# A change to a kernel

A Trainium2 kernel in raw Bass. Each change is traced through the code before it is run; then its result is given, and at the end why.

## The inputs

The reference program's inputs, by name, type and shape:

~~~text
L0_attn_a_x: float32 [8, 1024, 128]
L0_attn_a_Wqkv: float32 [384, 128]
L0_attn_a_bqkv: float32 [384]
L0_attn_a_gq: float32 [128]
L0_attn_a_gk: float32 [128]
L0_attn_a_Wout: float32 [128, 128]
L0_attn_a_bout: float32 [128]
L0_attn_a_gout: float32 [128]
L0_attn_b_time_decay: float32 [128]
L0_attn_b_time_first: float32 [128]
L0_attn_b_time_mix_k: float32 [1, 1, 128]
L0_attn_b_time_mix_v: float32 [1, 1, 128]
L0_attn_b_time_mix_r: float32 [1, 1, 128]
L0_attn_b_Wk: float32 [128, 128]
L0_attn_b_Wv: float32 [128, 128]
L0_attn_b_Wr: float32 [128, 128]
L0_attn_b_Wo: float32 [128, 128]
L0_ffn_Wr: float32 [8, 128]
L0_ffn_br: float32 [8]
L0_ffn_Wl1: float32 [8, 128, 512]
L0_ffn_bl1: float32 [8, 512]
L0_ffn_Wl2: float32 [8, 256, 128]
L0_ffn_bl2: float32 [8, 128]
L0_ffn_biases_N: float32 [8]
~~~

## The kernel

This version passes the check below. Parts that the changes do not touch are left out, as marked.

~~~python
from contextlib import ExitStack
import concourse.bass as bass
from concourse import mybir
F32 = mybir.dt.float32
F32R = mybir.dt.float32r
BF16 = mybir.dt.bfloat16
I32 = mybir.dt.int32
U32 = mybir.dt.uint32
ALU = mybir.AluOpType
ACT = mybir.ActivationFunctionType
AX = mybir.AxisListType
P = 128
BATCH, SEQ, D = 8, 1024, 128
TOKENS = BATCH * SEQ
TPC = 4
CHUNK = TPC * P
HALVES = SEQ // CHUNK
CHUNKS = TOKENS // CHUNK
TILES = TOKENS // P
HEADS, DH = 16, 8
NE, TOPK, HID = 8, 2, 256
HCH = HID // P
ROW_W = D + 2
NO_RESULT = TOKENS * TOPK
XPARTS = 2
XROWS = XPARTS * P
REGION = TOKENS + XROWS
STEP = 12
XTILES = -(-(TOKENS * TOPK // XROWS + NE - 1) // STEP) * STEP
SLOTS = 6
LOADED = XTILES
TILES_RUN = TOKENS * TOPK // XROWS + NE - 1
ROUNDS = XTILES // STEP
FINAL = TILES_RUN - (ROUNDS - 1) * STEP
WSLOTS = 4
GSLOTS = 3
# ... lines 37 to 43 stand in the diff
B_ALL = B_OUT + D
K_ID, K_TRI, K_BLOCK = 0, P, 2 * P
K_HEAD = 3 * P
K_IOTA = K_HEAD + HEADS
K_REGION = K_IOTA + NE
K_PART = K_REGION + NE
K_TILE = K_PART + 1
K_TOKEN = K_TILE + LOADED
K_ALL = K_TOKEN + TILES
GROUPS = BATCH * NE
V_DECAY, V_FIRST, V_MIXK, V_MIXV, V_MIXR = range(5)
def program(nc, x, cosine, sine, consts, w_qkv, w_out, g_qk, g_qk_swapped, g_out, bias_cols, w_router,
            router_rows, w_up, w_down, up_bias, down_bias, channel, w_k, w_v, w_r, w_o, out):
    with ExitStack() as ctx:
        def sb(name, shape, dt=F32):
            return ctx.enter_context(nc.sbuf_tensor(name, shape, dt))
        def sem(name):
            return ctx.enter_context(nc.semaphore(name))
        def sem2(name):
            return [sem(f"{name}{c}") for c in range(HALVES)]
        def dram(name, shape, dt=F32):
            return nc.dram_tensor(name, shape, dt).ap()
        x1_dram = dram("x1_dram", [TOKENS, D])
        x3_dram = dram("x3_dram", [TOKENS, D])
        queue_dram = dram("queue_dram", [NE * REGION, ROW_W])
        result_dram = dram("result_dram", [NO_RESULT + P + SLOTS, D])
        split_dram = dram("split_dram", [3, B_ALL], BF16)
        k_sb = sb("k_sb", [P, K_ALL])
        wqkv_sb = sb("wqkv_sb", [P, 3 * D])
        wout_sb = sb("wout_sb", [P, D])
        wrouter_sb = sb("wrouter_sb", [P, NE])
        up_bias_sb = sb("up_bias_sb", [P, NE * 2 * HCH])
        down_bias_sb = sb("down_bias_sb", [P, NE * D])
        rows_sb = sb("rows_sb", [P, 2 * NE])
        wdown_sb = sb("wdown_sb", [P, NE * HCH * D])
        gqk_sb = sb("gqk_sb", [P, 2 * D])
# ... lines 80 to 103 left out
        spacer = sb("spacer", [P, SPACERS, SPACER_W])
# ... lines 105 to 109 left out
        xres = halves("xres", [P, TPC, D])
        hmix = halves("hmix", [P, TPC, D])
        hffn = [halves(f"hffn{s}_", [P, TPC, ROW_W]) for s in range(2)]
# ... lines 113 to 116 left out
        shift2 = halves("shift2_", [P, TPC])
        stats2 = halves("stats2_", [P, TPC, 6])
        moment2 = halves("moment2_", [P, TPC, 2])
        rstd2 = halves("rstd2_", [P, TPC])
# ... lines 121 to 240 left out
        scale_ready, scale2_ready = sem2("scale_ready"), sem2("scale2_ready")
        var2_ready, rstd2_ready, h2_ready, h2_turned, h2t_ready = (
            sem2("var2_ready"), sem2("rstd2_ready"), sem2("h2_ready"), sem2("h2_turned"), sem2("h2t_ready"))
        score_ready, member_ready, rank_ready = sem("score_ready"), sem("member_ready"), sem("rank_ready")
        place_ready = sem("place_ready")
        queued = [sem2(f"queued{s}_") for s in range(2)]
# ... lines 247 to 259 left out
        gates_ready, gate_taken, weighted, first_added, xsum_ready = (
            sem("gates_ready"), sem("gate_taken"), sem2("weighted"), sem2("first_added"), sem2("xsum_ready"))
# ... lines 262 to 272 left out
        FIRST, SECOND = 0, 1
        PLACE_STEPS = 3
        SCATTERS = 16 * TPC * TOPK
        def queued_by(batches):
            return batches * SCATTERS + 16
# ... lines 278 to 304 left out
        def _(sp):
# ... lines 306 to 319 left out
            def store(c, m, dst, row):
                sp.wait_ge(xres_ready[c], m)
                sp.dma_start(rows(dst, row * HALVES + c), xres[c][:]).then_inc(x_stored[c], 16)
# ... lines 323 to 328 left out
            def experts(f):
                tails(f)
                for c in range(HALVES):
                    for s in range(2):
                        sp.wait_ge(queued[s][c], queued_by((f + 1) * BATCH // 2))
# ... lines 334 to 346 left out
                if f == FIRST:
                    with sp.Fori(0, LAST) as n:
# ... lines 349 to 407 left out
            with sp.Fori(1, BATCH - 1) as m:
# ... lines 409 to 417 left out
            experts(FIRST)
# ... lines 419 to 422 left out
            with sp.Fori(1, BATCH - 2) as b:
# ... lines 424 to 429 left out
            experts(SECOND)
# ... lines 431 to 433 left out
        def _(pool):
            def space(at, count):
                slot = at % SPACERS
# ... lines 437 to 440 left out
                if slot == SPACERS - 1 or at == count - 1:
                    clear.then_inc(spaced, 1)
            def scatter(m, s, spread=True):
                pool.wait_ge(place_ready, m)
                pool.sem_inc(place_taken, 1)
                for c in range(HALVES):
                    for j in range(TPC):
                        for k in range(TOPK):
                            at = (c * TPC + j) * TOPK + k
                            nc.gpsimd.indirect_dma_start(
                                queue_dram, bass.IndirectOffsetOnAxis(ap=place_i[s][:, at:at + 1], axis=0),
                                hffn[s][c][:, j, :], None).then_inc(queued[s][c], 16)
                            if spread:
                                space(at, BT * TOPK)
            def experts(f):
# ... lines 456 to 463 left out
                with pool.Fori(0, LAST) as n:
# ... lines 465 to 475 left out
            for c in range(HALVES):
                for s in range(2):
                    pool.dma_start(queue_dram[bass.ds((2 * s + c + 1) * REGION - 1, 1), :], tail_rows[0:1, :]).then_inc(queued[s][c], 16)
            for i in range(SLOTS):
                pool.dma_start(result_dram[bass.ds(NO_RESULT + P + i, 1), :], tail_rows[0:1, 0:D]).then_inc(y_stored[i], 16)
            nc.gpsimd.memset(spacer[:, SPACERS - 1, :], 0.0).then_inc(spaced, 1)
            with pool.Fori(0, 2) as n:
# ... lines 483 to 488 left out
            experts(FIRST)
            def combine(c, b, s):
                pool.wait_ge(x_loaded[c], b * 16 + 16 * BATCH)
                pool.wait_ge(weighted[c], b)
# ... lines 493 to 503 left out
            with pool.Fori(0, 2) as n:
# ... lines 505 to 511 left out
            experts(SECOND)
        @block.scalar
        def _(act):
# ... lines 515 to 524 left out
                nc.scalar.activation(rstd[c][:], moment[c][:, :, 1], ACT.Abs_reciprocal_sqrt, bias=ln_eps[:, 0:1]).then_inc(ready[c], 1)
            def normalise(c, ready, count, src, rstd, shift, dst, normed):
                act.wait_ge(ready[c], count)
                for j in range(TPC):
                    last = nc.scalar.activation(dst[c][:, j, 0:D], src[c][:, j, :], ACT.Identity, bias=shift[c][:, j:j + 1], scale=rstd[c][:, j:j + 1])
                last.then_inc(normed[c], 1)
            def copy_turned(c, m, done, src, dst, ready):
                act.wait_ge(done[c], m)
                nc.scalar.activation(dst, src, ACT.Copy).then_inc(ready[c], 1)
            def empty_qkv(m, tiles):
                for tile in tiles:
                    c, j = divmod(tile, TPC)
                    act.wait_ge(qkv_done, m * BT + (tile + 1 - BT))
                    nc.scalar.activation(qkv[c][:, j, 0:3 * D], ps_qkv[j % 2][:, 0:3 * D], ACT.Copy).then_inc(qkv_taken, 1)
            def norms(c, m):
                act.wait_ge(qkv_taken, m * BT + ((c + 1) * TPC - BT))
                for half in range(2):
                    for j in range(TPC):
                        last = nc.scalar.activation(squares[:, half, j, :], qkv[c][:, j, half * D:(half + 1) * D], ACT.Square,
                                                    accum_out=sumsq[c][:, half, j:j + 1])
                settle(last)
                nc.scalar.activation(qk_rstd[c][:], sumsq[c][:], ACT.Abs_reciprocal_sqrt, bias=rms_eps[:, 0:1], scale=1.0 / D).then_inc(qkrstd_ready[c], 1)
            def out_norms(c, m):
                act.wait_ge(out_ready[c], m)
                for j in range(TPC):
                    last = nc.scalar.activation(out_squares[:, j, :], tiles4(ps_half[c])[:, j, :], ACT.Square,
                                                accum_out=out_sum[c][:, j:j + 1])
                settle(last)
                nc.scalar.activation(out_rstd[c][:], out_sum[c][:], ACT.Abs_reciprocal_sqrt, bias=rms_eps[:, 0:1], scale=1.0 / D).then_inc(outrstd_ready[c], 1)
            def scale_relu(c, m, between=lambda: None):
                act.wait_ge(rotated_ready[c], m)
                act.wait_ge(qkrstd_ready[c], m)
                for half, dst, ready in ((1, kf[c], kf_ready[c]), (0, qf[c], qf_ready[c])):
                    for j in range(TPC):
                        last = nc.scalar.activation(dst[:, j, :], rotated[c][:, j, half * D:(half + 1) * D], ACT.Relu,
                                                    scale=qk_rstd[c][:, half, j:j + 1])
# ... lines 561 to 567 stand in the diff
                        for c in both:
                            inverse_deviations(c, ahead, var_ready, moment, rstd, rstd_ready)
                begin()
                if turned is not None:
                    scale_relu(0, turned)
                if done is not None:
                    for c in both:
                        copy_turned(c, done, attn_turned, ps_half[c], attn_t[c][:], attnt_ready)
                if turned is not None:
                    copy_turned(0, turned, qf_turned, ps_turn[0], qf_t[0][:], qft_ready)
                    scale_relu(1, turned, deviations_ahead)
                else:
                    deviations_ahead()
                if done is not None:
                    for c in both:
                        out_norms(c, done)
                if turned is not None:
                    copy_turned(1, turned, qf_turned, ps_turn[1], qf_t[1][:], qft_ready)
                if ahead is not None:
                    for c in both:
                        copy_turned(c, ahead, h_turned, ps_turn[c], hmix_t[c][:], ht_ready)
                    empty_qkv(ahead, range(0, 2))
# ... lines 590 to 595 stand in the diff
                    for c in both:
                        copy_turned(c, done, h2_turned, ps_half[c], hffn_t[c][:], h2t_ready)
                if ahead is not None:
                    for c in both:
                        norms(c, ahead)
            def plan(f):
                if f == FIRST:
                    act.wait_ge(weights_in, 16 * len(WEIGHTS))
                    nc.scalar.activation(exp_decay[:], ch_sb[:, V_DECAY:V_DECAY + 1], ACT.Exp)
                act.wait_ge(gate_in, f + 1)
                nc.scalar.activation(small_a, small_a, ACT.Exp).then_inc(gate_exp, 1)
            def take_gates(m):
                nc.scalar.activation(gate[:].rearrange("p (j k) -> p j k", k=TOPK),
                                     gate_all[:, bass.ds(m * BT - BT, BT), :], ACT.Copy).then_inc(gate_taken, 1)
                act.wait_ge(gate_taken, m)
            def weigh(c, m):
                act.wait_ge(results_in[c], m * 16)
                for at in range(TPC * TOPK):
# ... lines 614 to 619 stand in the diff
                    act.wait_ge(up_ready, done(f, t))
                    for h in range(HCH):
                        last = nc.scalar.activation(gated[i % GSLOTS][:, h, :], ps_up[i % 2][:, h, :], ACT.Silu, bias=tile_bias[i % STEP][:, h:h + 1])
                    last.then_inc(silu_ready, 1)
                def empty_x(t, i):
                    act.wait_ge(xtile_turned, done(f, t))
                    nc.scalar.activation(xt[i % 2][:], ps_xt[i % 2], ACT.Copy).then_inc(xt_ready, 1)
                def weights(i, e):
                    nc.scalar.dma_start(tile_up[i % WSLOTS][:], w_up[:, bass.ds(e * (2 * HID), 2 * HID)]).then_inc(tile_up_in[i % WSLOTS], 16)
                def steps(n, left):
                    first = n * STEP
                    e = read(mybir.EngineType.Activation, tile_expert[0:1, bass.ds(first + 2 + WSLOTS, min(STEP, left - 2 - WSLOTS))], NE - 1)
                    for i in range(min(STEP, left)):
                        if i + 2 < left:
                            silu_up(first + i + 2, i + 2)
                        if i + 2 + WSLOTS < left:
                            weights(i + 2 + WSLOTS, e[i])
                        if i + 4 < left:
                            empty_x(first + i + 4, i + 4)
                        if left == FINAL and f == FIRST:
                            if i == 1:
                                act.wait_ge(gates_ready, 1)
                                take_gates(1)
                            if i in (1, 2):
                                weigh(i - 1, 1)
                            if i == 6:
                                act.wait_ge(weighted[HALVES - 1], 1)
                                take_gates(2)
                            if i in (6, 7):
                                weigh(i - 6, 2)
                            if i == 7:
                                act.wait_ge(weighted[HALVES - 1], 2)
                act.wait_ge(table_ready, f + 1)
                e = read(mybir.EngineType.Activation, tile_expert[0:1, 0:2 + WSLOTS], NE - 1)
                for t in range(WSLOTS):
# ... lines 655 to 658 left out
                    silu_up(t, t)
                    weights(t + WSLOTS, e[t + WSLOTS])
                    empty_x(t + 2, t + 2)
                with act.Fori(0, LAST) as n:
                    steps(n, 2 * STEP)
                steps(LAST, FINAL)
            def normalise_in(b, s):
                for c in range(HALVES):
                    inverse_deviations(c, b + BATCH, var_ready, moment, rstd, rstd_ready)
                for c in range(HALVES):
                    normalise(c, scale_ready, b, xsum[s], rstd, shift, hmix, h_ready)
            def sequence(c, b):
                act.wait_ge(h_turned[c], b + BATCH)
                nc.scalar.activation(hseq[:, 1 + c * CHUNK:1 + (c + 1) * CHUNK], ps_turn3, ACT.Copy).then_inc(ht_ready[c], 1)
            def clamp_past(b):
                act.wait_ge(gap_ready, b)
                nc.scalar.activation(expo[:, 2, :], gap, ACT.Relu, bias=neg_w[:, 0:1])
                nc.scalar.activation(expo[:, 3, :], gap, ACT.Relu, bias=w_sb[:, 0:1], scale=-1.0).then_inc(clamped, 1)
            def exponentials(b):
                act.wait_ge(clamped, b * 2 - 1)
                nc.scalar.activation(expo[:, 2:4, :], expo[:, 2:4, :], ACT.Exp, scale=-1.0).then_inc(past_ex, 1)
                nc.scalar.activation(expo[:, 0, :], gap, ACT.Relu, bias=ch_sb[:, V_FIRST:V_FIRST + 1])
                nc.scalar.activation(expo[:, 1, :], gap, ACT.Relu, bias=neg_first[:, 0:1], scale=-1.0).then_inc(clamped, 1)
                act.wait_ge(clamped, b * 2)
                nc.scalar.activation(expo[:, 0:2, :], expo[:, 0:2, :], ACT.Exp, scale=-1.0).then_inc(now_ex, 1)
                act.wait_ge(r_ready, b)
                nc.scalar.activation(e_r, ps_r, ACT.Exp, scale=-1.0).then_inc(er_ready, 1)
            def invert(b):
                act.wait_ge(den_ready, b)
                for c in range(HALVES):
                    part = y_den[:, c * CHUNK:(c + 1) * CHUNK]
                    nc.scalar.activation(part, part, ACT.Abs_reciprocal_sqrt).then_inc(root_ready, 1)
                for c in range(HALVES):
                    part = y_den[:, c * CHUNK:(c + 1) * CHUNK]
                    act.wait_ge(root_ready, b * HALVES + (c + 1 - HALVES))
                    nc.scalar.activation(part, part, ACT.Square).then_inc(inverted, 1)
            def normalise_routed(c, b, s, before):
                act.wait_ge(queued[s][c], queued_by(before))
                normalise(c, scale2_ready, b, xres, rstd2, shift2, hffn[s], h2_ready)
            def route(b, s, before, between):
                for c in range(HALVES):
                    between(c)
                    normalise_routed(c, b, s, before)
                for c in range(HALVES):
                    copy_turned(c, b + BATCH, h2_turned, ps_half[c], hffn_t[c][:], h2t_ready)
            def deviations_routed(b):
                for c in range(HALVES):
                    inverse_deviations(c, b + BATCH, var2_ready, moment2, rstd2, rstd2_ready)
            def mixing(b, s, before, routed=True, ahead=True, weighed=True):
                def next_sequence(c):
                    if ahead:
                        sequence(c, b + 1)
                if routed:
                    deviations_routed(b - 1)
                if ahead:
                    normalise_in(b + 1, 1 - s)
                if routed:
                    route(b - 1, 1 - s, before, next_sequence)
                else:
                    for c in range(HALVES):
# ... lines 719 to 743 stand in the diff
            for c in range(HALVES):
                sequence(c, 1)
            clamp_past(1)
            exponentials(1)
            mixing(1, 1, None, routed=False)
            with act.Fori(0, 2) as n:
                mixing(n * 2 + 2, 0, n + BATCH // 2)
                mixing(n * 2 + 3, 1, n + BATCH // 2)
            mixing(6, 0, 6)
            mixing(7, 1, 6, weighed=False)
            mixing(8, 0, 7, ahead=False, weighed=False)
            deviations_routed(8)
            route(8, 0, 7, lambda c: None)
            plan(SECOND)
            experts(SECOND)
        @block.tensor
        def _(pe):
            def turn(dst, src):
                for j in range(TPC):
                    last = nc.tensor.transpose(dst[:, j * P:(j + 1) * P], src[:, j, 0:D], ident)
                return last
            def bias(dst, column, width, stop):
                return nc.tensor.matmul(dst, ones_bf[:], bias_rows[:, bass.ds(column, width)], start=False, stop=stop)
            def read_state(m):
                pe.wait_ge(state_ready, m)
                for c in range(HALVES):
                    pe.wait_ge(qft_ready[c], m)
                    for j in range(TPC):
                        q = qf_t[c][:, j * P:(j + 1) * P]
                        nc.tensor.matmul(tiles4(ps_half[c])[:, j, :], q, state[:, 0:D], start=True, stop=True)
                        last = nc.tensor.matmul(ps_den[c][:, j, :], q, state[:, D:RES_W], start=True, stop=True)
                last.then_inc(res_ready, 1)
            def project_qkv(m):
                for tile in range(BT):
                    c, j = divmod(tile, TPC)
# ... lines 779 to 799 left out
            def turn_for_router(c, m, s):
                pe.wait_ge(h2_ready[c], m)
                turn(ps_half[c], hffn[s][c]).then_inc(h2_turned[c], 1)
# ... lines 803 to 817 left out
            def attention(done, turned, ahead, s=0):
                both = range(HALVES)
                def take_keys(c):
                    keys_values(c, turned)
                    pe.wait_ge(qf_ready[c], turned)
                    turn(ps_turn[c], qf[c]).then_inc(qf_turned[c], 1)
                if done is not None:
                    for c in both:
                        pe.wait_ge(attn_ready[c], done)
                        turn(ps_half[c], attn[c]).then_inc(attn_turned[c], 1)
                if turned is not None:
                    take_keys(0)
                if done is not None:
                    for c in both:
                        project_out(c, done)
                if turned is not None:
                    take_keys(1)
                if ahead is not None:
                    for c in both:
                        pe.wait_ge(h_ready[c], ahead)
                        if turned is not None:
                            pe.wait_ge(qft_ready[c], turned)
                        turn(ps_turn[c], hmix[c]).then_inc(h_turned[c], 1)
                    project_qkv(ahead)
                if done is not None:
                    for c in both:
                        turn_for_router(c, done, s)
                    scores(done)
                if turned is not None:
                    read_state(turned)
                if done is not None:
                    ranks(done)
# ... lines 850 to 859 left out
            def experts(f):
# ... lines 861 to 900 left out
                with pe.Fori(0, LAST) as n:
# ... lines 902 to 918 left out
            def mixing(b, s, routed=True, ahead=True):
                both = range(HALVES)
                if ahead:
# ... lines 922 to 926 left out
                if ahead:
# ... lines 928 to 931 left out
                for c in both:
# ... lines 933 to 935 left out
                for c in both:
# ... lines 937 to 941 left out
                if ahead:
# ... lines 943 to 945 left out
                if ahead:
                    project(ps_v, 1, (1,)).then_inc(v_ready, 1)
                    for c in both:
# ... lines 949 to 959 left out
            attention(None, 1, 2)
            with pe.Fori(0, BATCH // 2 - 1) as n:
                attention(n * 2 + 1, n * 2 + 2, n * 2 + 3, 1)
                attention(n * 2 + 2, n * 2 + 3, n * 2 + 4, 0)
            attention(BATCH - 1, BATCH, None, 1)
            attention(BATCH, None, None, 0)
            plan(FIRST)
            experts(FIRST)
# ... lines 968 to 970 left out
            pe.wait_ge(ytile_ready, done(FIRST, TILES_RUN - 1) + YTILE_FIRST)
# ... lines 972 to 974 left out
            with pe.Fori(0, 2) as n:
# ... lines 976 to 979 left out
            mixing(8, 0, ahead=False)
# ... lines 981 to 984 left out
            plan(SECOND)
            experts(SECOND)
        @block.vector
        def _(dve):
# ... lines 989 to 999 left out
                need(mark(ins))
            dve.wait_ge(bias_in, 16)
            settle(nc.vector.tensor_copy(bias_parts[:, 0, :], bias_sb[:]))
            settle(nc.vector.tensor_tensor(bias_left[:], bias_sb[:], bias_parts[:, 0, :], ALU.subtract))
            settle(nc.vector.tensor_copy(bias_parts[:, 1, :], bias_left[:]))
            settle(nc.vector.tensor_tensor(bias_left[:], bias_left[:], bias_parts[:, 1, :], ALU.subtract))
            nc.vector.tensor_copy(bias_parts[:, 2, :], bias_left[:]).then_inc(split_done, 1)
            nc.vector.memset(bias_rows[:], 0.0).then_inc(rows_zero, 1)
            nc.vector.memset(ln_eps[:], LN_EPS)
            nc.vector.memset(rms_eps[:], RMS_EPS)
            both = range(HALVES)
            def moments(src, stats, moment, ready):
                counted = []
                for c in both:
                    for j in range(TPC):
                        last = nc.vector.bn_stats(stats[c][:, j, :], src[c][:, j, :])
                    counted.append(mark(last))
                for c in both:
                    need(counted[c])
                    for j in range(TPC):
                        last = nc.vector.bn_aggr(moment[c][:, j, :], stats[c][:, j, :])
                    last.then_inc(ready[c], 1)
            def scales(m, moment, rstd_ready, rstd, shift, ready):
                for c in both:
                    dve.wait_ge(rstd_ready[c], m)
                    nc.vector.scalar_tensor_tensor(shift[c][:], moment[c][:, :, 0], -1.0, rstd[c][:], ALU.mult, ALU.mult).then_inc(ready[c], 1)
            def scales_in(m):
                scales(m, moment, rstd_ready, rstd, shift, scale_ready)
            def scales_for_experts(m):
                scales(m, moment2, rstd2_ready, rstd2, shift2, scale2_ready)
            def normalise(m, src, moment, rstd_ready, rstd, dst, ready):
                for c in both:
                    dve.wait_ge(rstd_ready[c], m)
                    for j in range(TPC):
                        last = nc.vector.tensor_scalar(dst[c][:, j, 0:D], src[c][:, j, :], moment[c][:, j, 0:1], rstd[c][:, j:j + 1],
                                                       ALU.subtract, ALU.mult)
# ... lines 1036 to 1050 stand in the diff
                settle(nc.vector.tensor_tensor(biased[:], score[:], rows_sb[:, None, NE:2 * NE].to_broadcast([P, BT, NE]), ALU.add))
                nc.vector.tensor_copy(score_all[:, bass.ds(at, BT), :], score[:])
                for j in range(BT):
                    last = nc.vector.max(top8[:, j, :], biased[:, j, :])
                settle(last)
                for j in range(BT):
                    last = nc.vector.max_index(top_at[:, j, :], top8[:, j, :], biased[:, j, :])
                settle(last)
                settle(nc.vector.tensor_copy(top_f[:], top_at[:, :, 0:TOPK]))
                settle(nc.vector.tensor_tensor(
                    onehot[:], top_f[:, :, :, None].to_broadcast([P, BT, TOPK, NE]),
                    k_sb[:, None, None, K_IOTA:K_IOTA + NE].to_broadcast([P, BT, TOPK, NE]), ALU.is_equal))
                nc.vector.tensor_tensor(member[:], onehot[:, :, 0, :], onehot[:, :, 1, :], ALU.add).then_inc(member_ready, 1)
                for c in both:
                    nc.vector.tensor_copy(hffn[s][c][:, :, D + 1], top_f[:, c * TPC:(c + 1) * TPC, 1])
                nc.vector.tensor_copy(onehot_all[:, bass.ds(at, BT), :, :], onehot[:])
            def place(m, f, s):
                at = m * NE - (1 + f * BATCH) * NE
                dve.wait_ge(rank_ready, m)
                nc.vector.tensor_reduce(seen_new[:], member[:].rearrange("p j e -> p e j"), AX.X, ALU.add)
                nc.vector.tensor_tensor(place8[:], ps_rank, k_sb[:, None, K_REGION:K_REGION + NE].to_broadcast([P, BT, NE]), ALU.add).then_inc(place_step, 1)
                dve.wait_ge(place_step, m * PLACE_STEPS - 2)
                nc.vector.tensor_tensor(seen_by[:, bass.ds(at, NE)], seen[:], seen_new[:], ALU.add)
                nc.vector.tensor_tensor(seen[:], seen[:], seen_new[:], ALU.add).then_inc(seen_ready, 1)
                nc.vector.tensor_tensor(picked[:], onehot[:], place8[:, :, None, :].to_broadcast([P, BT, TOPK, NE]), ALU.mult).then_inc(place_step, 1)
                dve.wait_ge(place_step, m * PLACE_STEPS - 1)
                nc.vector.tensor_reduce(place_f[:], picked[:], AX.X, ALU.add).then_inc(place_step, 1)
                dve.wait_ge(place_step, m * PLACE_STEPS)
                nc.vector.tensor_copy(place_i[s][:], place_f[:].rearrange("p j k -> p (j k)")).then_inc(place_ready, 1)
            def plan(f):
                begin()
                if f == FIRST:
                    group = slice(0, GROUPS)
                    above, same = k_sb[group, K_TRI:K_TRI + 1 + GROUPS], k_sb[group, K_ID:K_ID + GROUPS]
                    nc.vector.tensor_copy(band[:], above[:, 1:])
                    nc.vector.tensor_scalar(stride[:], same, -1.0, None, ALU.mult)
# ... lines 1087 to 1115 left out
                if f == FIRST:
# ... lines 1117 to 1124 left out
            def combine(c, b, s):
                dve.wait_ge(x_loaded[c], b * 16 + 16 * BATCH)
                dve.wait_ge(weighted[c], b)
# ... lines 1128 to 1132 left out
            def way_in_moments(b, s):
                for c in both:
# ... lines 1135 to 1152 left out
            def experts(f):
# ... lines 1154 to 1172 left out
                def steps(n, left):
                    e = read(mybir.EngineType.DVE, tile_expert[0:1, bass.ds(n * STEP, min(STEP + 4, left))], NE - 1)
                    for i in range(min(STEP, left)):
                        if i + 2 < left:
                            gate(n, i + 2)
                        if left == FINAL and f == FIRST and i == FINAL - 1:
# ... lines 1179 to 1184 left out
                        if left == FINAL and f == FIRST:
# ... lines 1186 to 1191 left out
                        elif f == SECOND:
# ... lines 1193 to 1203 left out
                if f == FIRST:
                    with dve.Fori(0, LAST) as n:
# ... lines 1206 to 1210 left out
                if f == SECOND:
                    for m in (7, 8):
                        for c in both:
# ... lines 1214 to 1226 left out
            def divide(m):
                dve.wait_ge(res_ready, m)
                settled = [mark(nc.vector.tensor_scalar(den_a[c][:], ps_den[c], LIN_EPS, None, ALU.add)) for c in both]
                for c in both:
                    need(settled[c])
                    settled[c] = mark(nc.vector.reciprocal(rden[c][:], den_a[c][:]))
                heads = lambda a: a.rearrange("p j (h d) -> p j h d", d=DH)
                for c in both:
                    need(settled[c])
                    nc.vector.tensor_tensor(heads(attn[c][:]), heads(tiles4(ps_half[c])),
                                            rden[c][:, :, :, None].to_broadcast([P, TPC, HEADS, DH]), ALU.mult).then_inc(attn_ready[c], 1)
            def residual(m):
                scaled = []
                for c in both:
                    dve.wait_ge(outrstd_ready[c], m)
                    for j in range(TPC):
                        last = nc.vector.scalar_tensor_tensor(onorm[c][:, j, :], tiles4(ps_half[c])[:, j, :], out_rstd[c][:, j:j + 1],
                                                              gout_sb[:], ALU.mult, ALU.mult)
                    scaled.append(mark(last))
                for c in both:
                    dve.wait_ge(x_stored[c], m * 16)
                    dve.wait_ge(xold_loaded[c], m * 16)
                    need(scaled[c])
                    nc.vector.tensor_tensor(xres[c][:], onorm[c][:], xold[c][:], ALU.add).then_inc(xres_ready[c], 1)
                for c in both:
                    dve.wait_ge(xres_ready[c], m)
                moments(xres, stats2, moment2, var2_ready)
            def attention(done, turned, ahead, s=0, before=0, placed=None):
                if done is not None:
                    divide(done)
                if placed is not None:
                    place(placed, FIRST, 1 - s)
                if turned is not None:
                    rotate(1, turned)
                if ahead is not None:
                    for c in both:
                        dve.wait_ge(x_loaded[c], ahead * 16)
                    moments(xin, stats, moment, var_ready)
# ... lines 1265 to 1279 stand in the diff
                dve.wait_ge(k_ready, row)
                return mark(nc.vector.tensor_tensor_scan(top[:, after], w_sb[:].to_broadcast([P, SEQ]), ps_k, top[:, 0:1], ALU.add, ALU.max))
            def gaps(row, scanned):
                need(scanned)
                nc.vector.tensor_tensor(gap, ps_k, top[:, before], ALU.subtract).then_inc(gap_ready, 1)
            def weighted_values(row):
                dve.wait_ge(past_ex, row)
                dve.wait_ge(v_ready, row)
                nc.vector.tensor_tensor(ev, expo[:, 3, :], ps_v, ALU.mult).then_inc(ev_ready, 1)
            def states(row):
                dve.wait_ge(ev_ready, row)
                return (mark(nc.vector.tensor_tensor_scan(num[:, after], expo[:, 2, :], ev, num[:, 0:1], ALU.mult, ALU.add)),
                        mark(nc.vector.tensor_tensor_scan(den[:, after], expo[:, 2, :], expo[:, 3, :], den[:, 0:1], ALU.mult, ALU.add)))
            def outputs(row, num_done, den_done):
                dve.wait_ge(now_ex, row)
                nc.vector.tensor_tensor(y_b, expo[:, 1, :], ps_v, ALU.mult)
                need(num_done)
                num_done = mark(nc.vector.tensor_tensor(y_num, expo[:, 0, :], num[:, before], ALU.mult))
                need(den_done)
                den_done = mark(nc.vector.tensor_tensor(y_den, expo[:, 0, :], den[:, before], ALU.mult))
                need(num_done)
                nc.vector.tensor_tensor(y_num, y_num, y_b, ALU.add)
                need(den_done)
                settle(nc.vector.tensor_tensor(y_den, y_den, expo[:, 1, :], ALU.add))
                dve.wait_ge(er_ready, row)
                nc.vector.scalar_tensor_tensor(y_den, e_r, 1.0, y_den, ALU.add, ALU.mult).then_inc(den_ready, 1)
            def divided(row):
                for c in both:
                    part = slice(c * CHUNK, (c + 1) * CHUNK)
                    dve.wait_ge(inverted, row * HALVES + (c + 1 - HALVES))
                    nc.vector.tensor_tensor(rwkv[:, part], y_num[:, part], y_den[:, part], ALU.mult).then_inc(rwkv_ready[c], 1)
            def mixing(b, s, before, routed=True, ahead=True, two_ahead=True):
                begin()
                weighted_values(b)
                scans = states(b)
                if routed:
                    scales_for_experts(b + (BATCH - 1))
                if ahead:
                    scales_in(b + (1 + BATCH))
                outputs(b, *scans)
                if ahead:
                    scanned = maxima(b + 1)
                divided(b)
                if ahead:
                    gaps(b + 1, scanned)
                if routed:
                    choose(b + (BATCH - 1), SECOND, 1 - s, before)
                for c in both:
                    dve.wait_ge(xres_ready[c], b + BATCH)
                moments(xres, stats2, moment2, var2_ready)
                if routed:
                    place(b + (BATCH - 1), SECOND, 1 - s)
# ... lines 1332 to 1334 left out
            for c in both:
# ... lines 1336 to 1340 left out
            for c in both:
# ... lines 1342 to 1372 left out
            attention(None, 1, 2)
            begin()
            attention(1, 2, 3, 1, 0)
            with dve.Fori(0, BATCH // 2 - 2) as n:
                attention(n * 2 + 2, n * 2 + 3, n * 2 + 4, 0, n, placed=n * 2 + 1)
                attention(n * 2 + 3, n * 2 + 4, n * 2 + 5, 1, n + 1, placed=n * 2 + 2)
            attention(BATCH - 2, BATCH - 1, BATCH, 0, BATCH // 2 - 2, placed=BATCH - 3)
            attention(BATCH - 1, BATCH, None, 1, BATCH // 2 - 1, placed=BATCH - 2)
            attention(BATCH, None, None, 0, BATCH // 2 - 1, placed=BATCH - 1)
            place(BATCH, FIRST, 0)
            plan(FIRST)
            experts(FIRST)
# ... lines 1385 to 1388 left out
            with dve.Fori(0, 2) as n:
# ... lines 1390 to 1393 left out
            mixing(8, 0, 7, ahead=False, two_ahead=False)
            begin()
            scales_for_experts(2 * BATCH)
            choose(2 * BATCH, SECOND, 0, 7)
            place(2 * BATCH, SECOND, 0)
            plan(SECOND)
            experts(SECOND)
# ... lines 1401 to 1454 left out
~~~

## The check

Each version is built for the chip and then run in the instruction-level simulator with its race detector on. The run must end, and the outputs must be finite and agree with the reference within bounds. A version can fail by a data race, a semaphore race, a deadlock, NaN or inf, wrong values, a read of memory that it has not written, or a refusal by the build. The simulator fills memory that was never written with NaN and refuses most reads of bytes that still belong to an earlier tile. The race detector takes semaphore waits and drains, with what follows from them, as order. Queue order serves between TensorE's matmuls and transposes, except in the row-tile case below; on another engine it does not order a compute instruction's write after an earlier compute instruction's read, whatever the distance. It also counts as data races, when nothing orders them, two engines on one PSUM bank and 32-partition quadrant, reads included; two matmuls from different row tiles of one tiling mode into one bank and quadrant; and two Pool instructions in which different Q7 cores both read or both write the same 16 partitions, the cores being counted from each operand's start partition. A wait on an engine's compute instruction covers its earlier compute instructions. Most reads of SBUF or PSUM bytes last written under another tensor's name are refused, padding included.

## Change 1, to the kernel above

~~~diff
--- before.py
+++ after.py
@@ -37,7 +37,7 @@
 RES_W = D + HEADS
 BT = HALVES * TPC
 RING = 4
-SPACERS, SPACER_W = 8, 256
+SPACERS, SPACER_W = 8, 176
 LN_EPS, RMS_EPS, LIN_EPS = 1e-5, 1.1920929e-07, 1e-6
 NO_PAST = -1e38
 B_QKV, B_OUT = 0, 3 * D
@@ -561,7 +561,7 @@
                     last.then_inc(ready, 1)
                     if half:
                         between()
-            def attention(done, turned, ahead):
+            def attention(done, turned, ahead, s=0, before=0):
                 both = range(HALVES)
                 def deviations_ahead():
                     if ahead is not None:
@@ -590,6 +590,10 @@
                 if done is not None:
                     for c in both:
                         inverse_deviations(c, done, var2_ready, moment2, rstd2, rstd2_ready)
+                if done is not None:
+                    for c in both:
+                        act.wait_ge(queued[s][c], queued_by(before))
+                        normalise(c, scale2_ready, done, xres, rstd2, shift2, hffn[s], h2_ready)
                 if ahead is not None:
                     empty_qkv(ahead, range(2, BT))
                 if done is not None:
@@ -614,6 +618,11 @@
                     col = c * TPC * TOPK + at
                     last = nc.scalar.activation(back_x[c][:, at, :], back_x[c][:, at, :], ACT.Copy, scale=gate[:, col:col + 1])
                 last.then_inc(weighted[c], 1)
+            def weight(m):
+                take_gates(m)
+                for c in range(HALVES):
+                    weigh(c, m)
+                act.wait_ge(weighted[HALVES - 1], m)
             def experts(f):
                 def silu_up(t, i):
                     act.wait_ge(bias_ready, done(f, t))
@@ -719,25 +728,22 @@
                         next_sequence(c)
                 invert(b)
                 if weighed:
-                    take_gates(b + 2)
-                    weigh(0, b + 2)
+                    weight(b + 2)
+                if ahead:
+                    clamp_past(b + 1)
                 for c in range(HALVES):
                     act.wait_ge(mixed_ready[c], b)
                     act.wait_ge(x_stored[c], (b + BATCH) * 16)
                     nc.scalar.activation(xres[c][:], tiles4(ps_half[c]), ACT.Copy).then_inc(xres_ready[c], 1)
-                if weighed:
-                    weigh(1, b + 2)
-                    act.wait_ge(weighted[HALVES - 1], b + 2)
-                if ahead:
-                    clamp_past(b + 1)
                 if ahead:
                     exponentials(b + 1)
             attention(None, None, 1)
             attention(None, 1, 2)
-            with act.Fori(1, BATCH - 1) as m:
-                attention(m, m + 1, m + 2)
-            attention(BATCH - 1, BATCH, None)
-            attention(BATCH, None, None)
+            with act.Fori(0, BATCH // 2 - 1) as n:
+                attention(n * 2 + 1, n * 2 + 2, n * 2 + 3, 1, n)
+                attention(n * 2 + 2, n * 2 + 3, n * 2 + 4, 0, n)
+            attention(BATCH - 1, BATCH, None, 1, BATCH // 2 - 1)
+            attention(BATCH, None, None, 0, BATCH // 2 - 1)
             plan(FIRST)
             experts(FIRST)
             normalise_in(1, 1)
@@ -1036,15 +1042,10 @@
                     last.then_inc(ready[c], 1)
             def normalise_in(m):
                 normalise(m, xin, moment, rstd_ready, rstd, hmix, h_ready)
-            def normalise_for_experts(m, s, before):
-                for c in both:
-                    dve.wait_ge(queued[s][c], queued_by(before))
-                normalise(m, xres, moment2, rstd2_ready, rstd2, hffn[s], h2_ready)
             def choose(m, f, s, before=0):
                 at = m * BT - (1 + f * BATCH) * BT
                 for c in both:
-                    if f == SECOND:
-                        dve.wait_ge(queued[s][c], queued_by(before))
+                    dve.wait_ge(queued[s][c], queued_by(before))
                     nc.vector.tensor_copy(hffn[s][c][:, :, D], k_sb[:, bass.ds(at + (K_TOKEN + c * TPC), TPC)])
                 dve.wait_ge(score_ready, m)
                 settle(nc.vector.tensor_tensor(score[:], ps_score, rows_sb[:, None, 0:NE].to_broadcast([P, BT, NE]), ALU.add))
@@ -1265,15 +1266,16 @@
                     normalise_in(ahead)
                 if done is not None:
                     residual(done)
-                    normalise_for_experts(done, s, before)
                 if turned is not None:
                     dve.wait_ge(vk_ready, turned)
                     nc.vector.tensor_tensor(state[:, 0:D], ps_vk[:, 0:D], k_sb[:, K_BLOCK:K_BLOCK + P], ALU.mult)
                     nc.vector.tensor_scalar(state[:, D:RES_W], k_sb[:, K_HEAD:K_HEAD + HEADS], ps_vk[:, D:D + 1], None, ALU.mult).then_inc(state_ready, 1)
+                if done is not None:
+                    scales_for_experts(done)
                 if ahead is not None:
                     rotate(0, ahead)
                 if done is not None:
-                    choose(done, FIRST, s)
+                    choose(done, FIRST, s, before)
                     begin()
             before, after = slice(0, SEQ), slice(1, 1 + SEQ)
             def maxima(row):
~~~

### Trace

1. The hunks, in order.
- `SPACER_W` 256 -> 176: the width of `spacer` and of Pool's spacing memsets.
- ACT `attention` gains `s` and `before`.
- ACT `attention` gains, after `inverse_deviations(c, done, var2_ready, ...)`, a wait on `queued[s][c]` and `normalise(c, scale2_ready, done, xres, rstd2, shift2, hffn[s], h2_ready)`.
- A helper `weight(m)` collects `take_gates`, both `weigh` calls and the wait on `weighted[1]`.
- ACT `mixing` weighs both halves before the `xres` copies, and `clamp_past(b + 1)` moves ahead of them.
- The ACT attention loop is unrolled by two, with `s` = 1, 0 and `before` = n.
- DVE loses `normalise_for_experts`, and `choose` waits on `queued` in both phases.
- DVE `attention` gains `scales_for_experts(done)` after the state writes, and `choose` receives `before`.

2. Spacer. The tensor is [128, 8, 176] fp32, smaller than before. The printed memset covers `spacer[:, SPACERS - 1, :]`, and `spaced` still gets one increment per last slot. The width enters no printed count. The order between scatters is carried by `queued`, not by this duration. Nothing fails here in the printed lines.

3. ACT loop indices. n=0 gives attention(1,2,3,s=1,before=0) and (2,3,4,0,0). n=1 gives (3,4,5,1,1) and (4,5,6,0,1). n=2 gives (5,6,7,1,2) and (6,7,8,0,2). The tails are (7,8,None,1,3) and (8,None,None,0,3). DVE has (1,..,1,0), then (2,..,0,n) and (3,..,1,n+1), then (6,..,0,2), (7,..,1,3) and (8,..,0,3). PE uses s=1 for odd batches and s=0 for even ones. All three agree.

4. Can the new ACT wait deadlock in the first phase? For done=3, ACT waits `queued[1][c] >= queued_by(1)`, which is batch 1's scatter. DVE places batch 1 in attention(2,3,4,placed=1), one call earlier. ACT then waits `scale2_ready[c] >= 3`. DVE reaches `scales_for_experts(3)` after `residual(3)` and `vk_ready`. PE issues the keys before `project_qkv`, so the tiles that ACT has not emptied yet (2 to 7) do not hold `vk_ready` back. `rstd2_ready` is incremented by ACT just before its new waits. DVE's `rotate(0, ahead)`, which may need ACT's later `empty_qkv`, stands after the scales. No cycle closes.

5. Hazards of the new first-phase ACT reads and writes.
- `shift2[c]` is written by DVE and ACT waits `scale2_ready[c] >= done`. In this phase DVE increments it once per batch, so value m means batch m.
- `xres` and `shift2` are overwritten by DVE for done+1. DVE has first passed `dve.wait_ge(score_ready, m)` in `choose(done)`. PE's scores follow `h2t_ready`, which follows `h2_turned`, which follows ACT's `h2_ready`. The reads are ordered.
- `rstd2` is rewritten by ACT itself. Queue order alone would not serve, but ACT's `copy_turned(c, done, h2_turned, ...)` waits for PE, which waited on `h2_ready`.
- `moment2` is read by the DVE scales and rewritten by DVE moments; the path scale2_ready -> ACT -> PE -> `score_ready` orders it.
- `hffn[s][c][:, :, 0:D]` is written by ACT and columns D and D+1 by DVE, which are disjoint bytes. Each engine waits on `queued` for the old scatter. The new scatter waits on `place_ready`, which comes after `score_ready`.

6. Operands. `activation` with Identity, `bias=shift[...]` and `scale=rstd[...]` as [P,1] pointers from SBUF is a form the same helper already uses. The Trainium skill (ScalarE: Activation LUTs) gives func(scale*in+bias) with pointer operands. rstd*x - mean*rstd equals the removed (x-mean)*rstd. The build and the values are fine.

7. `weight` in mixing. `weigh(1, b+2)` now precedes the `xres` copies. It waits `results_in[1] >= (b+2)*16`. The issue of that gather and the consumption by `combine` stand partly in left-out lines, so a cycle cannot be shown. `gate` is overwritten by `take_gates(b+2)` after the previous call's wait on `weighted[1]`, which covers its readers.

8. `clamp_past(b+1)` earlier. It waits `gap_ready >= b+1`, which DVE increments after `divided(b)` and so after `states(b)` and `outputs(b)` have read `expo`. `divided(b)` needs `inverted` from ACT's `invert(b)`, still ahead of it. DVE waits for `xres_ready` only after `gaps`, so no cycle. Any aliases of `gap` are declared in left-out lines.

9. What else counts on `scale2_ready`? It has a second user: `normalise_routed` calls `normalise(c, scale2_ready, b, xres, rstd2, shift2, hffn[s], h2_ready)` with b = 1..8, not b + BATCH. Before the change, `scales_for_experts` ran only in the second phase, so b was exact. Now DVE calls it for done = 1..8 in the first phase. The semaphore therefore stands at 8 before the first mixing, and every wait with b <= 8 is met at once. The diff does not touch this count, and no clear is printed.

10. Does another wait order the read of `shift2`? Take mixing(2). ACT does `deviations_routed(1)`, then `normalise_in(3, ...)`, which waits `scale_ready[c] >= 3`. DVE's mixing(2) issues `scales_for_experts(9)` and then `scales_in(11)`, whose increment takes `scale_ready` to 3. A wait on an engine's compute instruction covers its earlier compute instructions, so `shift2` for routed batch 1 is ready. The same holds for b = 3..7, all with `ahead=True`. The suspicion closes for those.

11. Now mixing(8), ACT side: `mixing(8, 0, 7, ahead=False, weighed=False)`. `deviations_routed(7)` increments `rstd2_ready` to 15. `normalise_in` is skipped, and `next_sequence` does nothing. `normalise_routed(c, 7, 1, 7)` waits `queued[1][c] >= queued_by(7)`, an earlier scatter's count, then `scale2_ready[c] >= 7`, already at 8 + 6 = 14. ACT then reads `shift2[c]`. DVE writes those bytes in `scales_for_experts(15)` after `rstd2_ready >= 15`. DVE's write and ACT's read both follow the same ACT increment, and nothing orders one after the other. `scale2_ready` would have to be awaited at 15.

12. The same occurs in `route(8, 0, 7, lambda c: None)` after `deviations_routed(8)`: the wait is 8 where 16 is needed, against DVE `scales_for_experts(16)`. If ACT wins, `hffn` gets the previous batch's shift, so the values may also be wrong, but the race detector meets the unordered pair in either timing. The increments of `scale2_ready` come from one DVE stream and the low counts were met long ago, so the fault is the unordered data rather than competing increments.

13. Weighing. The first phase is sound as printed, and steps 7 and 8 leave only unseen lines. The certain fault is `shift2` in mixing(8), a DVE write and an ACT read with no order, because the second-phase count was left relative while the semaphore now carries eight more increments. The forecast is a data race in SBUF.

Verdict before the run: it fails with a data race (chance of passing: 5 in 100).

### Result

The version failed with a data race.

~~~text
RaceCondition: Single-core race (core 0)
READ(rstd2_0) without proper synchronization with prior op WRITE(rstd2_0) which is Activation instruction #1265, but this READ is only synchronized with Activation instructions through #1262.
Prior Instruction I-4946 : ACT Activation wait:S[var2_ready0]>=15 out=[dt.float32@rstd2_0_set:[[4, 128], [1, 4]]] in=[dt.float32@moment2_0_set+1:[[8, 128], [2, 4]], dt.float32@ln_eps_set:[[1, 128], [1, 1]], 1, 0] func=ActivationFunctionType.Abs_reciprocal_sqrt  update:S[rstd2_ready0]++1
Current Instruction I-4951 : ACT Activation wait:S[scale2_ready0]>=7 out=[dt.float32@hffn1_0_set:[[520, 128], [1, 128]]] in=[dt.float32@xres0_set:[[512, 128], [1, 128]], dt.float32@shift2_0_set:[[4, 128], [1, 1]], dt.float32@rstd2_0_set:[[4, 128], [1, 1]], 0] func=ActivationFunctionType.Identity 
~~~

## Trying a fix

Step 11 found it. The reader I-4951 waits only `scale2_ready[0]` >= 7 in `mixing(8)`; the message names `rstd2_0`, written by #1265 (I-4946), where the step names `shift2`. Waiting for `b + BATCH`, here 15, orders both; it also mends step 12's wait of 8.

~~~diff
--- before.py
+++ after.py
@@ -704,5 +704,5 @@
             def normalise_routed(c, b, s, before):
                 act.wait_ge(queued[s][c], queued_by(before))
-                normalise(c, scale2_ready, b, xres, rstd2, shift2, hffn[s], h2_ready)
+                normalise(c, scale2_ready, b + BATCH, xres, rstd2, shift2, hffn[s], h2_ready)
             def route(b, s, before, between):
                 for c in range(HALVES):
~~~

Eight first-phase increments plus one per routed batch give 9 to 16, which the patched waits now name exactly. DVE issues each such scale before the `scales_in` of the same mixing, and it needs only `rstd2_ready`, which ACT has already raised, so no cycle closes. `scale2_ready` at 15 follows DVE's wait on `rstd2_ready` at 15, so the write of `rstd2` is covered too. The remaining risk is a fault hidden in the second plan or experts. Chance of passing: 88 in 100.

The patched version passed the check.

The pass confirms that `b + BATCH` supplies the missing order; the patched version was not run on a chip. It cures the fault and keeps every hunk. No other printed place needs mending, and no overlap that was sound is lost.

The forecast's "before the `scales_in` of the same mixing" holds for mixings 2 to 7 only. Scales 15 and 16 have none after them. Nor does a scale need only `rstd2_ready`: 9 to 15 each stand behind the `past_ex`, `v_ready` and `ev_ready` waits of their own mixing in DVE's queue, and 16 stands behind all of `mixing(8)`.

## Why change 1 failed

A wait for at least a count orders only the increments up to that count. The rule that decides is this count, read from the code. Before the change the semaphore counted the second phase alone, so a wait for the routed batch's own number was exact, even in the last mixing.

A chip is exposed as well through `shift2`: engines are unsynchronized, so ACT may read the previous batch's values (not run). For `rstd2_0` less can be said: the Trainium skill (VectorE: DVE Perf Modes) records stale same-engine reads, ScalarE included, between consecutive instructions with no semaphore, and here the write of `rstd2_1` stands between.

The trace in hindsight. The forecast was right. Steps 9 to 11 decided it and hold. The trace named the `shift2` pair, DVE write against ACT read. The message reports the companion pair at the same wait, ACT's own write and later read of `rstd2_0`, which no step names; step 5 treated only the rewrite of `rstd2` after its read, in the first phase. The failing version's run stopped before the second place, in step 12, which the same line cures. Steps 2, 7 and 8 leaned on left-out lines; the pass of the patched version, which keeps those edits, raised no fault there in the simulator, though no run tested them alone.

To carry over. When a change makes an earlier phase increment a semaphore that a later phase already awaits, recount every later wait on it. Check especially the peeled last call, where a neighbouring wait that hid a stale count is skipped.
